# A change to a kernel

A Trainium2 kernel in raw Bass for eight cores. Each change is traced through the code before it is run; then its result is given, and at the end why.

## The inputs

From the reference program:

~~~python
kernel_name = 'mk_recurrent_d2_jaxref_r8_1193d6'
~~~

The reference program's inputs, by name, type and shape, before any split over the cores:

~~~text
L0_attn_x: float32 [2, 1024, 128]
L0_attn_wq: float32 [128, 128]
L0_attn_wk: float32 [128, 128]
L0_attn_wv: float32 [128, 128]
L0_attn_wo: float32 [128, 128]
L0_ffn_w_gate: float32 [352, 128]
L0_ffn_w_up: float32 [352, 128]
L0_ffn_w_down: float32 [128, 352]
L1_attn_w_qkvb: float32 [3088, 128]
L1_attn_w_o: float32 [128, 1024]
L1_attn_ln_g: float32 [128]
L1_attn_ln_b: float32 [128]
L1_ffn_Wr: float32 [128, 4]
L1_ffn_br: float32 [4]
L1_ffn_W1: float32 [4, 128, 512]
L1_ffn_b1: float32 [4, 512]
L1_ffn_W2: float32 [4, 512, 128]
L1_ffn_b2: float32 [4, 128]
~~~

## The kernel

This version passes the check below. Parts that the changes do not touch are left out, as marked.

~~~python
import concourse.bass as bass
from concourse import mybir
from contextlib import ExitStack
CORES = 8
P = 128
SEQS, SEQ, D = 2, 1024, 128
BLOCKS = SEQ // P
HALF = SEQ // 2
HB = BLOCKS // 2
CHUNKS = 4
CHUNK_TILES = [[(i, t) for i in (2 * n, 2 * n + 1) for t in range(SEQS)] for n in range(CHUNKS)]
DVE_TILES = (2, 1, 1, 0)
HEADS, DH = 16, 64
HD = HEADS * DH
FF0 = 352
BLK = 16
EXPERTS, FF1, TOPK = 4, 512, 2
FT = FF1 // P
NF = EXPERTS * FT
SMALL = HEADS + EXPERTS
NB = 3 * HD + SMALL
EPS = 1e-5
SCALE0 = float(D) ** -0.5
SCALE1 = float(DH) ** -0.5
def recurrent_d2_kernel(nc, x, w_attn0, w_gate_up, w_down, rope, w_qkvb, w_o, rows, w1, b1, w2, b2, out):
    fp32 = mybir.dt.float32
    i32 = mybir.dt.int32
    ALU = mybir.AluOpType
    ACT = mybir.ActivationFunctionType
    X_AX = mybir.AxisListType.X
    EXPONENT = 0x7F800000
    MAGIC = 1.5 * 2.0 ** 22
    ctx = ExitStack()
    with ctx:
        def sb(name, shape, dt=fp32):
            return ctx.enter_context(nc.sbuf_tensor(name, shape, dt))
        def pb(name, shape):
            return ctx.enter_context(nc.psum_tensor(name, shape, fp32))
        def sem(name):
            return ctx.enter_context(nc.semaphore(name))
        X = sb("X", [P, BLOCKS, SEQS, D])
        XN_ROPE = sb("XN_ROPE", [P, 4 * SEQ])
        XNT = sb("XNT", [P, SEQS, BLOCKS, P])
        KCS = sb("KCS", [P, 2, SEQS, SEQ])
        PRT = sb("PRT", [P, 2, SEQS, SEQ])
        XN = XN_ROPE[:, 0:2 * SEQ].rearrange("p (i t d) -> p i t d", i=BLOCKS, t=SEQS)
        ROPE = XN_ROPE[:, 2 * SEQ:4 * SEQ].rearrange("p (m s) -> p m s", m=2)
        KC, KS = KCS[:, 0, :, :], KCS[:, 1, :, :]
        PR, PT = PRT[:, 0, :, :], PRT[:, 1, :, :]
        WA = sb("WA", [P, 6, D])
        WVO = sb("WVO", [P, D])
        WGU_ALL = sb("WGU", [P, 2 * 3 * D])
        WGU = WGU_ALL[:, :].rearrange("p (n c k) -> p n c k", n=2, c=3)
        WD = sb("WD", [P, FF0])
        WGUT = sb("WGUT", [P, 2, FF0])
        WDT = sb("WDT", [P, 3, D])
        WB = sb("WB", [P, NB])
        W1 = sb("W1", [P, EXPERTS * FF1])
        WO = sb("WO", [P, HD // P, D])
        ROWS = sb("ROWS", [P, 2 * D + EXPERTS])
# ... lines 61 to 65 left out
        lower = sb("lower", [P, EXPERTS, EXPERTS])
        minus_half = sb("minus_half", [P, 4])
        table = sb("table", [P, 1])
# ... lines 69 to 73 left out
        QP = sb("QP", [P, 2, 2, SEQS, P])
        QR = sb("QR", [P, 2, SEQS, P])
        KRAW = sb("KRAW", [P, 2, SEQS, 2 * P])
        xq = sb("xq", [P, SEQS * D])
        xqT = sb("xqT", [P, SEQS, P])
        def quant_buffers(name, width):
            return [sb(f"{name}_{part}", [P, n]) for part, n in
                    (("amax", width // BLK), ("scale", width // BLK), ("twice", width // BLK), ("inv", width // BLK), ("exp", width))]
# ... lines 82 to 90 left out
        AT = sb("AT", [P, SEQS, P])
# ... lines 92 to 100 left out
        rstd1 = sb("rstd1", [P, SEQS])
        x1n = sb("x1n", [P, SEQS, D])
        x1T = sb("x1T", [P, SEQS, P])
        sm = sb("sm", [P, SEQS, SMALL])
        tb = sb("tb", [P, SEQS, HEADS])
        sig = sb("sig", [P, SEQS, HEADS])
        lg = sb("lg", [P, SEQS, EXPERTS])
        lmax = sb("lmax", [P, SEQS])
        ls = sb("ls", [P, SEQS, EXPERTS])
        lexp = sb("lexp", [P, SEQS, EXPERTS])
        gt = sb("gt", [P, SEQS, EXPERTS, EXPERTS])
        eq = sb("eq", [P, SEQS, EXPERTS, EXPERTS])
        rank = sb("rank", [P, SEQS, EXPERTS])
# ... lines 114 to 116 left out
        EX = XN_ROPE[:, :].rearrange("p (n c) -> p n c", n=4)
        F = KCS[:, :, :, :].rearrange("p m t s -> p (m t) s")
        PD = PRT[:, :, :, :].rearrange("p m t s -> p (m t) s")
        fs = sb("fs", [P, 4, HEADS])
        rs = sb("rs", [P, 4, HEADS])
        rr = sb("rr", [P, 4, HEADS])
        dots = sb("dots", [P, 4, HEADS])
        nd = sb("nd", [P, 4, HEADS])
        zz = sb("zz", [P, 3, HEADS])
        rz = sb("rz", [P, 3, HEADS])
        cc = sb("cc", [P, 10, HEADS])
        OX = sb("OX", [P, HD])
        OV = WB[:, 0:2 * HD].rearrange("p (t c) -> p t c", t=SEQS)
        OT = XNT
        hT = sb("hT", [P, 4, SEQS * P])
        HT_SLOTS = [hT[:, k, :] for k in range(4)] + [KRAW[:, k // 2, k % 2, :] for k in range(4)]
# ... lines 133 to 142 left out
        R0 = pb("R0", [P, 1024])
        R1 = pb("R1", [P, 1024])
        HH = pb("HH", [P, 1024])
        YY = pb("YY", [P, 1024])
        XT_SLOTS = (R0[:, 0:512], R0[:, 512:1024], R1[:, 0:512], R1[:, 512:1024])
        K_SLOTS = (HH[:, 512:1024], YY[:, 0:512], R0[:, 0:512], R0[:, 512:1024])
        S_SLOTS = (R1, HH)
        HQ_SLOTS = (YY[:, 512:1024], R0[:, 512:1024])
        GU_SLOTS = (YY, R0)
        QK_SLOTS = (R1, R0, HH, R1)
        V_SLOTS = (YY, R0)
        DOWN = (YY[:, 0:D], HH[:, 512:512 + D])
        X1T_SLOTS = (R0[:, 0:P], HH[:, 2 * P:3 * P])
        SM = R0[:, 768:768 + SEQS * SMALL]
        H = [HH[:, 0:256], HH[:, 512:768], R1[:, 0:256], R1[:, 512:768]] + [HH[:, f % 2 * 512:f % 2 * 512 + 256] for f in range(4, NF)]
        Y = [R1[:, k * 256:(k + 1) * 256] for k in range(EXPERTS)]
        OT_SLOTS = (HH, YY)
        WO_SLOTS = (R0[:, 0:D], R0[:, 512:512 + D])
# ... lines 161 to 164 left out
        wo_in, b2_in, rows_in = sem("wo_in"), sem("b2_in"), sem("rows_in")
        ident_zeroed, const_ready = sem("ident_zeroed"), sem("const_ready")
        dve_step = sem("dve_step")
# ... lines 168 to 183 left out
        hqT_done, hqT_copied, down_done, down_tanh = sem("hqT_done"), sem("hqT_copied"), sem("down_done"), sem("down_tanh")
        x1_ready, var1_ready, rstd1_ready, x1n_ready = sem("x1_ready"), sem("var1_ready"), sem("rstd1_ready"), sem("x1n_ready")
        x1T_done, x1T_ready = sem("x1T_done"), sem("x1T_ready")
        small_done, small_copied, beta_tanh = sem("small_done"), sem("small_copied"), sem("beta_tanh")
        logits_ready, lexp_ready, gates_ready = sem("logits_ready"), sem("lexp_ready"), sem("gates_ready")
        qk_done, qk_relu, qk_exp, feat_ready = sem("qk_done"), sem("qk_relu"), sem("qk_exp"), sem("feat_ready")
        prod_ready = sem("prod_ready")
        v_done = sem("v_done")
        o0_ready, v1_read, o1_ready = sem("o0_ready"), sem("v1_read"), sem("o1_ready")
# ... lines 193 to 199 left out
        def by_head(ap):
            return ap.rearrange("p (h d) -> p h d", d=DH)
        def by_seq(ap):
            return ap.rearrange("p (t k) -> p t k", t=SEQS)
        def flat(ap):
            return ap.rearrange("p t d -> p (t d)")
        @block.sync
        def _(sp):
# ... lines 208 to 211 left out
            sp.dma_start(WD[:, :], w_down).then_inc(wd_in, 16)
            sp.dma_start(WB[:, :], w_qkvb).then_inc(wb_in, 16)
            sp.dma_start(W1[:, :].rearrange("p (e f) -> p e f", e=EXPERTS), w1.rearrange("e d f -> d e f")).then_inc(w1_in, 16)
            sp.dma_start(ROWS[:, :], rows).then_inc(rows_in, 16)
            sp.dma_start(B1[:, :], b1).then_inc(b1_in, 16)
            sp.dma_start(B2[:, :], b2).then_inc(b2_in, 16)
# ... lines 218 to 224 left out
        def _(pool):
            gp = nc.gpsimd
            gp.memset(ident[:, :], 0.0).then_inc(ident_zeroed, 1)
            gp.memset(minus_half[:, :], -0.5).then_inc(const_ready, 1)
            gp.memset(lower[:, :, :], 0.0).then_inc(const_ready, 1)
            pool.wait_ge(ident_zeroed, 1)
            gp.affine_select(out=ident[:, :], in_=ident[:, :], compare_op=ALU.not_equal, fill=1.0, base=0,
                             pattern=[[-1, P]], channel_multiplier=1).then_inc(const_ready, 1)
            pool.wait_ge(const_ready, 3)
            for e in range(1, EXPERTS):
                gp.memset(lower[:, e, 0:e], 1.0).then_inc(const_ready, 1)
            def chunk_rstd(n):
                cols = slice(4 * n, 4 * n + 4)
                pool.wait_ge(var_ready, n + 1)
                gp.tensor_tensor(rstd[:, cols], ve[:, cols], minus_half[:, :], ALU.pow).then_inc(rstd_ready, 1)
            for n in range(CHUNKS):
                chunk_rstd(n)
            def fp4_scaled(w, q, b, inv_ready, mult):
                pool.wait_ge(inv_ready, 1)
                blocked = w.rearrange("p (n k) -> p n k", k=BLK)
                gp.tensor_tensor(blocked, blocked, q[3][:, b].unsqueeze(2).broadcast_to([P, b.stop - b.start, BLK]),
                                 ALU.mult).then_inc(mult, 1)
            def fp4_rounded(w, q, b, exp_ready, step, done):
                blocked = w.rearrange("p (n k) -> p n k", k=BLK)
                e = q[4][:, b.start * BLK:b.stop * BLK]
                pool.wait_ge(exp_ready, 1)
                gp.tensor_tensor(w, w, e, ALU.add).then_inc(step, 1)
                pool.wait_ge(step, 1)
                gp.tensor_tensor(w, w, e, ALU.subtract).then_inc(step, 1)
                pool.wait_ge(step, 2)
                gp.tensor_tensor(blocked, blocked, q[1][:, b].unsqueeze(2).broadcast_to([P, b.stop - b.start, BLK]),
                                 ALU.mult).then_inc(done, 1)
# ... lines 257 to 261 left out
            def sine(n):
                cols = slice(2 * n * P, 2 * n * P + 2 * P)
                pool.wait_ge(k_copied, n + 1)
                pool.wait_ge(rope_in[0], 16)
                gp.tensor_tensor(KS[:, :, cols], KRAW[:, n, :, :], ROPE[:, 1, cols].unsqueeze(1).broadcast_to([P, SEQS, 2 * P]),
                                 ALU.mult).then_inc(ks_ready, 1)
# ... lines 268 to 276 left out
            def product(n, f0, f1):
                pool.wait_ge(feat_ready, max(f0, f1) + 1)
                gp.tensor_tensor(PD[:, n, :], F[:, f0, :], F[:, f1, :], ALU.mult).then_inc(prod_ready, 1)
# ... lines 280 to 283 left out
            def rstd_out(t):
                pool.wait_ge(var2_ready, t + 1)
                gp.tensor_tensor(rstd2[:, t:t + 1], ve2[:, t:t + 1], minus_half[:, 0:1], ALU.pow).then_inc(rstd2_ready, 1)
# ... lines 287 to 289 left out
        def _(act):
# ... lines 291 to 297 left out
            def normalise(n):
                act.wait_ge(nmr_ready, n + 1)
                for i, t in CHUNK_TILES[n][DVE_TILES[n]:]:
                    col = 2 * i + t
                    sc.activation(XN[:, i, t, :], X[:, i, t, :], ACT.Identity, bias=nmr[:, col:col + 1],
                                  scale=rstd[:, col:col + 1]).then_inc(xn_act, 1)
            def copy_xnT(n):
                act.wait_ge(xnT_done, n + 1)
                sc.activation(XNT[:, :, 2 * n:2 * n + 2, :], XT_SLOTS[n].rearrange("p (t i k) -> p t i k", t=SEQS, i=2),
                              ACT.Copy).then_inc(xnT_ready, 1)
            def copy_keys(n):
                act.wait_ge(k_done, n + 1)
                sc.activation(KRAW[:, n, :, :], by_seq(K_SLOTS[n]), ACT.Copy).then_inc(k_copied, 1)
# ... lines 311 to 327 left out
            def gate(t):
                act.wait_ge(gu_done, t + 1)
                sc.activation(tg[:, t, :], GU_SLOTS[t][:, 0:FF0], ACT.Tanh, scale=0.5).then_inc(gate_tanh, 1)
            def exp_scores(t, h):
                act.wait_ge(nmax_ready, t + 1)
                sc.activation(PR[:, t, h * HALF:h * HALF + HALF], S_SLOTS[t][:, h * 512:h * 512 + 512], ACT.Exp,
                              bias=nmax[:, t:t + 1], scale=SCALE0, accum_out=rsum[:, t, h:h + 1]).then_inc(p_ready, 1)
            def copy_pT(t):
                act.wait_ge(pT_done, 2 * t + 1)
                sc.activation(PT[:, t, 0:HALF], S_SLOTS[t][:, 0:512], ACT.Copy).then_inc(pT_copied, 1)
            def copy_at(t):
                act.wait_ge(at_done, t + 1)
                sc.activation(AT[:, t, :], S_SLOTS[t][:, 0:P], ACT.Copy).then_inc(at_copied, 1)
            def copy_pT1(t):
                act.wait_ge(pT_done, 2 * t + 2)
                sc.activation(PT[:, t, HALF:SEQ], S_SLOTS[t][:, 512:1024], ACT.Copy).then_inc(pT_copied, 1)
            gate(0)
            gate(1)
            def copy_hidden(t):
                act.wait_ge(hqT_done, t + 1)
                sc.activation(hqT[:, 0:2, t, :], HQ_SLOTS[t][:, 0:2 * P].rearrange("p (c k) -> p c k", c=2), ACT.Copy).then_inc(hqT_copied, 1)
                sc.activation(hqT[0:96, 2, t, :], HQ_SLOTS[t][0:96, 2 * P:3 * P], ACT.Copy).then_inc(hqT_copied, 1)
            def tanh_down(t):
                act.wait_ge(down_done, t + 1)
                sc.activation(td[:, t, :], DOWN[t], ACT.Tanh, scale=0.5).then_inc(down_tanh, 1)
            def copy_x1T(t):
                act.wait_ge(x1T_done, t + 1)
                sc.activation(x1T[:, t, :], X1T_SLOTS[t], ACT.Copy).then_inc(x1T_ready, 1)
            exp_scores(0, 0)
            exp_scores(0, 1)
            copy_pT(0)
            copy_pT1(0)
            act.wait_ge(wdT_done, 1)
            sc.activation(WDT[:, 0:2, :].rearrange("p c d -> p (c d)"), YY[:, D:3 * D], ACT.Copy).then_inc(wdT_copied, 1)
            sc.activation(WDT[0:96, 2, :], YY[0:96, 3 * D:4 * D], ACT.Copy).then_inc(wdT_copied, 1)
            exp_scores(1, 0)
            exp_scores(1, 1)
# ... lines 365 to 373 left out
            def relu(n):
                act.wait_ge(qk_done, n + 1)
                sc.activation(EX[:, n, :], QK_SLOTS[n][:, :], ACT.Relu, scale=-1.0).then_inc(qk_relu, 1)
            def exp(n):
                act.wait_ge(qk_relu, n + 1)
                sc.activation(EX[:, n, :], EX[:, n, :], ACT.Exp, scale=-1.0).then_inc(qk_exp, 1)
            relu(0)
            exp(0)
# ... lines 382 to 384 left out
            relu(2)
            exp(2)
            act.wait_ge(small_done, 1)
            sc.activation(sm[:, :, :].rearrange("p t c -> p (t c)"), SM, ACT.Copy).then_inc(small_copied, 1)
            relu(3)
            act.wait_ge(small_copied, 1)
            sc.activation(tb[:, :, :], sm[:, :, 0:HEADS], ACT.Tanh, scale=0.5).then_inc(beta_tanh, 1)
            exp(3)
            act.wait_ge(logits_ready, 1)
            sc.activation(lexp[:, :, :], ls[:, :, :], ACT.Exp).then_inc(lexp_ready, 1)
            sc.activation(table[:, :], minus_half[:, 0:1], ACT.Gelu)
            act.wait_ge(b1_in, 16)
            def copy_oT(t, half):
                act.wait_ge(oT_done, 2 * t + half + 1)
                sc.activation(OT[:, t, 4 * half:4 * half + 4, :].rearrange("p c k -> p (c k)"),
                              OT_SLOTS[t][:, half * 512:half * 512 + 512], ACT.Copy).then_inc(oT_copied, 1)
            for f in range(NF):
                act.wait_ge(mlp1_done, f + 1)
                if f >= 8:
                    act.wait_ge(mlp2_done, f // FT - 1)
                sc.activation(HT_SLOTS[f % 8], H[f], ACT.Gelu, bias=B1[:, f:f + 1]).then_inc(hT_ready, 1)
            act.wait_ge(gwT_done, 1)
            sc.activation(gwT[:, :, :], by_seq(HH[0:EXPERTS, 0:256]), ACT.Copy).then_inc(gwT_copied, 1)
            act.wait_ge(bias_done, 1)
            sc.activation(mo[:, 1, :, :], by_seq(HH[:, 512:768]), ACT.Copy).then_inc(bias_copied, 1)
            for t in range(SEQS):
                for half in range(2):
                    copy_oT(t, half)
            act.wait_ge(moe_summed, 1)
            sc.activation(tm[:, :, :], mo[:, 1, :, :], ACT.Tanh).then_inc(moe_tanh, 1)
        @block.vector
        def _(dve):
            v = nc.vector
            steps = [0]
            def mark(ins):
                steps[0] += 1
                ins.then_inc(dve_step, 1)
                return steps[0]
            def need(step):
                dve.wait_ge(dve_step, step)
            def link(ins):
                need(mark(ins))
            def blocks(ap):
                return ap.rearrange("p (n k) -> p n k", k=BLK)
            def one_statistic(col):
                return v.bn_stats(st[:, col, :], X[:, col // 2, col % 2, :])
            def statistics(n):
                dve.wait_ge(x_in[n], 16)
                for col in range(4 * n, 4 * n + 4):
                    last = one_statistic(col)
                return mark(last)
            def moments(n, step):
                need(step)
                for col in range(4 * n, 4 * n + 4):
                    last = v.bn_aggr(mv[:, col, :], st[:, col, :])
                link(last)
                v.tensor_scalar(ve[:, 4 * n:4 * n + 4], mv[:, 4 * n:4 * n + 4, 1], EPS, None, ALU.add).then_inc(var_ready, 1)
            def normalise(n):
                dve.wait_ge(rstd_ready, n + 1)
                cols = slice(4 * n, 4 * n + 4)
                v.scalar_tensor_tensor(nmr[:, cols], mv[:, cols, 0], -1.0, rstd[:, cols], ALU.mult, ALU.mult).then_inc(nmr_ready, 1)
                for i, t in CHUNK_TILES[n][:DVE_TILES[n]]:
                    col = 2 * i + t
                    v.tensor_scalar(XN[:, i, t, :], X[:, i, t, :], mv[:, col, 0:1], rstd[:, col:col + 1],
                                    ALU.subtract, ALU.mult).then_inc(xn_dve, 1)
            def block_max(q, src, b):
                return v.tensor_reduce(q[0][:, b], blocks(src), axis=X_AX, op=ALU.max, apply_absolute_value=True)
            def block_scale(q, b):
                return v.tensor_scalar(q[1][:, b], q[0][:, b], 1.0 / 6.0, 1e-12, ALU.mult, ALU.max)
            def block_inverse(q, b):
                return v.reciprocal(q[3][:, b], q[1][:, b])
            def times(q, part, dst, src, b):
                n = b.stop - b.start
                return v.tensor_tensor(blocks(dst), blocks(src), q[part][:, b].unsqueeze(2).broadcast_to([P, n, BLK]), ALU.mult)
            def exponent(q, src, e):
                return v.tensor_scalar(q[4][:, e].bitcast(i32), src.bitcast(i32), EXPONENT, None, ALU.bitwise_and)
            def magic(q, e):
                return v.tensor_scalar(q[4][:, e], q[4][:, e], 1.0, MAGIC, ALU.max, ALU.mult)
            def round_up(q, a, e):
                return v.tensor_tensor(a, a, q[4][:, e], ALU.add)
            def round_off(q, a, e):
                return v.tensor_tensor(a, a, q[4][:, e], ALU.subtract)
# ... lines 467 to 503 left out
            Q = HH[:, 0:512].rearrange("p (m t k) -> p m t k", m=2, t=SEQS)
# ... lines 505 to 523 left out
            def chunk(n):
                return slice(2 * n * P, 2 * n * P + 2 * P)
            def of_chunk(n, source, table, dst):
                dve.wait_ge(k_copied if n < 2 else k_done, n + 1)
                dve.wait_ge(rope_in[n // 2], 16)
                v.tensor_tensor(dst[:, :, chunk(n)], source, ROPE[:, table, chunk(n)].unsqueeze(1).broadcast_to([P, SEQS, 2 * P]),
                                ALU.mult).then_inc(kc_ready, 1)
            def cosine(n):
                of_chunk(n, KRAW[:, n, :, :] if n < 2 else by_seq(K_SLOTS[n]), 0, KC)
            def sine(n):
                of_chunk(n, by_seq(K_SLOTS[n]), 1, KS)
# ... lines 535 to 565 left out
            def half_max(t, h):
                dve.wait_ge(scores_done, 2 * h + t + 1)
                return mark(v.tensor_reduce(smax[:, t, h:h + 1], S_SLOTS[t][:, h * 512:h * 512 + 512], axis=X_AX, op=ALU.max))
            def row_max(t, step):
                need(step)
                v.tensor_scalar(nmax[:, t:t + 1], smax[:, t, 0:1], smax[:, t, 1:2], -SCALE0, ALU.max, ALU.mult).then_inc(nmax_ready, 1)
# ... lines 572 to 577 left out
            def silu(t):
                dve.wait_ge(gate_tanh, t + 1)
                return mark(v.scalar_tensor_tensor(sg[:, t, :], tg[:, t, :], 1.0, GU_SLOTS[t][:, 0:FF0], ALU.add, ALU.mult))
            def times_up(t):
                v.tensor_tensor(sg[:, t, :], sg[:, t, :], GU_SLOTS[t][:, 512:512 + FF0], ALU.mult).then_inc(h_read, 1)
            nb = FF0 // BLK
            b, e = [slice(t * nb, t * nb + nb) for t in range(SEQS)], [slice(t * FF0, t * FF0 + FF0) for t in range(SEQS)]
            def half_scales(t):
                ins = v.tensor_scalar(q_h[2][:, b[t]], q_h[0][:, b[t]], 1.0 / 6.0, 2e-12, ALU.mult, ALU.max)
                step = mark(ins)
                v.tensor_scalar(q_h[1][:, b[t]], q_h[0][:, b[t]], 0.5 / 6.0, 1e-12, ALU.mult, ALU.max)
                return step
            def half_inverse(t):
                return v.reciprocal(q_h[3][:, b[t]], q_h[2][:, b[t]])
# ... lines 592 to 625 left out
            def ffn_gated(t):
                dve.wait_ge(down_tanh, t + 1)
                return mark(v.scalar_tensor_tensor(g0[:, t, :], td[:, t, :], 1.0, DOWN[t], ALU.add, ALU.mult))
            def attention_gated(t):
                dve.wait_ge(s_done, t + 1)
                return mark(v.scalar_tensor_tensor(g0[:, t, :], S_SLOTS[t][:, P:2 * P], rinv[:, t:t + 1], g0[:, t, :], ALU.mult, ALU.mult))
            def residual(t):
                v.scalar_tensor_tensor(x1[:, t, :], g0[:, t, :], 0.5, X[:, 0, t, :], ALU.mult, ALU.add).then_inc(x1_ready, 1)
            def variance(t):
                dve.wait_ge(x1_ready, t + 1)
                link(v.bn_stats(st1[:, t, :], x1[:, t, :]))
                link(v.bn_aggr(mv1[:, t, :], st1[:, t, :]))
                v.tensor_scalar(ve1[:, t:t + 1], mv1[:, t, 1:2], EPS, None, ALU.add).then_inc(var1_ready, 1)
            def normalise1(t):
                dve.wait_ge(rstd1_ready, t + 1)
                v.tensor_scalar(x1n[:, t, :], x1[:, t, :], mv1[:, t, 0:1], rstd1[:, t:t + 1], ALU.subtract,
                                ALU.mult).then_inc(x1n_ready, 1)
# ... lines 643 to 668 left out
            def features(n):
                dve.wait_ge(qk_exp, n + 1)
                v.scalar_tensor_tensor(F[:, n, :], QK_SLOTS[n][:, :], 0.0, EX[:, n, :], ALU.max, ALU.add).then_inc(feat_ready, 1)
            def sum_features(n):
                dve.wait_ge(feat_ready, n + 1)
                return mark(v.tensor_reduce(fs[:, n, :], by_head(F[:, n, :]), axis=X_AX, op=ALU.add))
            def dot(n, k):
                dve.wait_ge(prod_ready, k)
                return mark(v.tensor_reduce(dots[:, n, :], by_head(PD[:, n, :]), axis=X_AX, op=ALU.add))
            def weigh(dst, values, coef):
                return v.tensor_tensor(by_head(dst), by_head(values),
                                       cc[:, coef, :].unsqueeze(2).broadcast_to([P, HEADS, DH]), ALU.mult)
            features(0)
            s0 = sum_features(0)
            features(1)
            s1 = sum_features(1)
            features(2)
            dve.wait_ge(small_copied, 1)
            dve.wait_ge(rows_in, 16)
            link(v.tensor_tensor(lg[:, :, :], sm[:, :, HEADS:SMALL],
                                 ROWS[:, 2 * D:].unsqueeze(1).broadcast_to([P, SEQS, EXPERTS]), ALU.add))
            link(v.tensor_reduce(lmax[:, :], lg[:, :, :], axis=X_AX, op=ALU.max))
            v.tensor_tensor(ls[:, :, :], lg[:, :, :], lmax[:, :].unsqueeze(2).broadcast_to([P, SEQS, EXPERTS]),
                            ALU.subtract).then_inc(logits_ready, 1)
            full = [P, SEQS, EXPERTS, EXPERTS]
            other = lg[:, :, :].unsqueeze(2).broadcast_to(full)
            theirs = lg[:, :, :].unsqueeze(3).broadcast_to(full)
            dve.wait_ge(const_ready, 6)
            v.tensor_tensor(gt[:, :, :, :], other, theirs, ALU.is_gt)
            link(v.tensor_tensor(eq[:, :, :, :], other, theirs, ALU.is_equal))
            link(v.tensor_tensor(eq[:, :, :, :], eq[:, :, :, :], lower[:, :, :].unsqueeze(1).broadcast_to(full), ALU.mult))
            k = mark(v.tensor_tensor(gt[:, :, :, :], gt[:, :, :, :], eq[:, :, :, :], ALU.add))
            features(3)
            need(k)
            k = mark(v.tensor_reduce(rank[:, :, :], gt[:, :, :, :], axis=X_AX, op=ALU.add))
            s2 = sum_features(2)
            s3 = sum_features(3)
            need(s3)
            ks = mark(v.reciprocal(rs[:, :, :], fs[:, :, :]))
            d0 = dot(0, 1)
            d1 = dot(1, 2)
            d3 = dot(3, 3)
            dve.wait_ge(beta_tanh, 1)
            kb = mark(v.tensor_scalar(sig[:, :, :], tb[:, :, :], 0.5, 0.5, ALU.mult, ALU.add))
            need(ks)
            v.tensor_tensor(rr[:, 1:3, :], rs[:, 1:3, :], rs[:, 2:4, :], ALU.mult)
            v.tensor_tensor(rr[:, 0, :], rs[:, 0, :], rs[:, 1, :], ALU.mult)
            ks = mark(v.tensor_tensor(rr[:, 3, :], rs[:, 1, :], rs[:, 3, :], ALU.mult))
            dve.wait_ge(lexp_ready, 1)
            need(k)
            k = mark(v.scalar_tensor_tensor(wsel[:, :, :], rank[:, :, :], float(TOPK), lexp[:, :, :], ALU.is_lt, ALU.mult))
            need(ks)
            ks = mark(v.tensor_tensor(nd[:, 0:2, :], dots[:, 0:2, :], rr[:, 0:2, :], ALU.mult))
            need(k)
            k = mark(v.tensor_reduce(wsum[:, :], wsel[:, :, :], axis=X_AX, op=ALU.add))
            need(ks)
            ks = mark(v.tensor_scalar(zz[:, 0, :], nd[:, 0, :], EPS, None, ALU.add))
            need(k)
            k = mark(v.reciprocal(wsum[:, :], wsum[:, :]))
            need(ks)
            ks = mark(v.reciprocal(rz[:, 0, :], zz[:, 0, :]))
            need(k)
            v.scalar_tensor_tensor(gw[:, :, :], wsel[:, :, :], 0.5, wsum[:, :].unsqueeze(2).broadcast_to([P, SEQS, EXPERTS]),
                                   ALU.mult, ALU.mult).then_inc(gates_ready, 1)
            need(ks)
            link(v.scalar_tensor_tensor(cc[:, 9, :], sig[:, 0, :], SCALE1 / (1 + EPS), rz[:, 0, :], ALU.mult, ALU.mult))
            d2 = dot(2, 4)
            ks = mark(v.tensor_tensor(cc[:, 0, :], cc[:, 9, :], nd[:, 0, :], ALU.mult))
            need(d2)
            k = mark(v.tensor_tensor(nd[:, 2:4, :], dots[:, 2:4, :], rr[:, 2:4, :], ALU.mult))
            need(ks)
            dve.wait_ge(v_done, 1)
            weigh(OV[:, 0, :], V_SLOTS[0][:, :], 0).then_inc(o0_ready, 1)
            need(k)
            k = mark(v.tensor_scalar(zz[:, 1, :], nd[:, 3, :], EPS, None, ALU.add))
            d1 = mark(v.scalar_tensor_tensor(zz[:, 2, :], nd[:, 1, :], EPS, nd[:, 2, :], ALU.add, ALU.add))
            v.tensor_tensor(cc[:, 4, :], sig[:, 1, :], nd[:, 2, :], ALU.mult)
            need(d1)
            k = mark(v.reciprocal(rz[:, 1:3, :], zz[:, 1:3, :]))
            need(k)
            k = mark(v.tensor_tensor(cc[:, 3, :], nd[:, 3, :], rz[:, 1, :], ALU.mult))
            v.scalar_tensor_tensor(cc[:, 8, :], sig[:, 0, :], SCALE1 / (1 + EPS), rz[:, 2, :], ALU.mult, ALU.mult)
            need(k)
            k = mark(v.tensor_tensor(cc[:, 5, :], cc[:, 4, :], cc[:, 3, :], ALU.mult))
            need(k)
            d1 = mark(v.scalar_tensor_tensor(cc[:, 1, :], cc[:, 5, :], SCALE1, rz[:, 2, :], ALU.mult, ALU.mult))
            k = mark(v.tensor_tensor(cc[:, 6, :], cc[:, 5, :], cc[:, 3, :], ALU.mult))
            need(d1)
            dve.wait_ge(v_done, 2)
            weigh(OV[:, 1, :], V_SLOTS[1][:, :], 1).then_inc(v1_read, 1)
            need(k)
            link(v.tensor_tensor(cc[:, 7, :], nd[:, 1, :], cc[:, 6, :], ALU.subtract))
            link(v.tensor_tensor(cc[:, 2, :], cc[:, 7, :], cc[:, 8, :], ALU.mult))
            k = mark(weigh(OX[:, :], V_SLOTS[0][:, :], 2))
            need(k)
            dve.wait_ge(v1_read, 1)
            for half in range(2):
                cols = slice(half * 512, half * 512 + 512)
                v.tensor_tensor(OV[:, 1, cols], OV[:, 1, cols], OX[:, cols], ALU.add).then_inc(o1_ready, 1)
            def weigh_expert(ex):
                for t in range(SEQS):
                    y = Y[ex][:, t * D:(t + 1) * D]
                    ins = v.scalar_tensor_tensor(mo[:, ex % 2, t, :], y, gw[:, t, ex:ex + 1], mo[:, (ex + 1) % 2, t, :],
                                                 ALU.mult, ALU.add)
                return ins
            dve.wait_ge(gates_ready, 1)
            dve.wait_ge(bias_copied, 1)
            for ex in range(EXPERTS):
# ... lines 777 to 779 left out
                else:
                    weigh_expert(ex).then_inc(moe_summed, 1)
            def attended(t):
                dve.wait_ge(wo_done, t + 1)
                return mark(v.tensor_tensor(y1[:, t, :], WO_SLOTS[t], x1n[:, t, :], ALU.add))
            def statistic2(t):
                return mark(v.bn_stats(st2[:, t, :], y1[:, t, :]))
            def moments2(t):
                return mark(v.bn_aggr(mv2[:, t, :], st2[:, t, :]))
            def variance2(t):
                v.tensor_scalar(ve2[:, t:t + 1], mv2[:, t, 1:2], EPS, None, ALU.add).then_inc(var2_ready, 1)
            def centred(t):
                return mark(v.scalar_tensor_tensor(yn[:, t, :], y1[:, t, :], mv2[:, t, 0:1], gscale[:, t, :], ALU.subtract, ALU.mult))
            def result(t):
                dve.wait_ge(rstd2_ready, t + 1)
                v.scalar_tensor_tensor(OUT[:, t, :], yn[:, t, :], rstd2[:, t:t + 1], gbias[:, t, :], ALU.mult, ALU.add).then_inc(out_ready, 1)
            need(attended(0))
            need(statistic2(0))
            need(moments2(0))
            variance2(0)
            dve.wait_ge(moe_tanh, 1)
            link(v.scalar_tensor_tensor(gm[:, :, :], tm[:, :, :], 1.0, mo[:, 1, :, :], ALU.add, ALU.mult))
            kg = mark(v.tensor_tensor(gscale[:, :, :], gm[:, :, :], ROWS[:, 0:D].unsqueeze(1).broadcast_to([P, SEQS, D]), ALU.mult))
            kb = mark(v.tensor_tensor(gbias[:, :, :], gm[:, :, :], ROWS[:, D:2 * D].unsqueeze(1).broadcast_to([P, SEQS, D]), ALU.mult))
            ky = attended(1)
            need(kg)
            kc = centred(0)
            need(ky)
            ky = statistic2(1)
            need(kb)
            kb = mark(v.tensor_tensor(gbias[:, :, :], gbias[:, :, :], x1[:, :, :], ALU.add))
            need(ky)
            need(moments2(1))
            variance2(1)
            need(kc)
            need(kb)
            result(0)
            need(centred(1))
            result(1)
        @block.tensor
        def _(pe):
            mm = nc.tensor.matmul
            tr = nc.tensor.transpose
            pe.wait_ge(const_ready, 3)
            for _ in range(22):
                tr(YY[:, 512:512 + P], ident[:, :], ident[:, :])
            def transpose_xn(n):
                for tile in range(4):
                    i, t = tile // 2, tile % 2
                    before = sum(DVE_TILES[:n])
                    if tile < DVE_TILES[n]:
                        pe.wait_ge(xn_dve, before + tile + 1)
                    else:
                        pe.wait_ge(xn_act, 4 * n - before + tile - DVE_TILES[n] + 1)
                    last = tr(XT_SLOTS[n][:, (2 * t + i) * P:(2 * t + i + 1) * P], XN[:, 2 * n + i, t, :], ident[:, :])
                last.then_inc(xnT_done, 1)
            def keys(n):
                pe.wait_ge(xnT_ready, n + 1)
                mm(K_SLOTS[n], WA[:, 2, :], XNT[:, :, 2 * n:2 * n + 2, :], start=True, stop=True).then_inc(k_done, 1)
            transpose_xn(0)
            pe.wait_ge(wa_in, 16)
# ... lines 841 to 845 left out
            transpose_xn(1)
            mm(YY[:, 896:1024], WA[:, 4, :], WA[:, 5, :], start=True, stop=True).then_inc(wvo_done, 1)
            keys(1)
            transpose_xn(2)
# ... lines 850 to 857 left out
            def scores(h, t):
                pe.wait_ge(qr_ready, 2)
                pe.wait_ge(kc_ready, (2, 6)[h])
                if h == 0:
                    pe.wait_ge(ks_ready, 2)
                cols = slice(h * HALF, h * HALF + HALF)
                mm(S_SLOTS[t][:, h * 512:h * 512 + 512], QR[:, 0, t, :], KC[:, t, cols], start=True, stop=False)
                mm(S_SLOTS[t][:, h * 512:h * 512 + 512], QR[:, 1, t, :], KS[:, t, cols], start=False, stop=True).then_inc(scores_done, 1)
            def transpose_gate_up(n):
                pe.wait_ge((wgate_quant, wup_quant)[n], 1)
                for c in range(3):
                    w = min(P, FF0 - c * P)
                    last = tr(YY[:, n * 512 + c * P:n * 512 + c * P + w], WGU[0:w, n, c, :], ident[0:w, 0:w])
                last.then_inc(wguT_done, 1)
            def gate_up(t):
                for n in range(2):
                    last = mm(GU_SLOTS[t][:, n * 512:n * 512 + FF0], xqT[:, t, :], WGUT[:, n, :], start=True, stop=True)
                last.then_inc(gu_done, 1)
# ... lines 876 to 885 left out
            def transpose_p(t, h):
                pe.wait_ge(p_ready, 2 * t + h + 1)
                for i in range(HB):
                    last = tr(S_SLOTS[t][:, h * 512 + i * P:h * 512 + (i + 1) * P],
                              PR[:, t, h * HALF + i * P:h * HALF + (i + 1) * P], ident[:, :])
                last.then_inc(pT_done, 1)
            def attend(t):
                for i in range(BLOCKS):
                    if i % HB == 0:
                        pe.wait_ge(pT_copied, 2 * t + i // HB + 1)
                    last = mm(S_SLOTS[t][:, 0:P], XN[:, i, t, :], PT[:, t, i * P:(i + 1) * P], start=i == 0, stop=i == BLOCKS - 1)
                last.then_inc(at_done, 1)
            def attention_out(t):
                pe.wait_ge(at_copied, t + 1)
                mm(S_SLOTS[t][:, P:2 * P], AT[:, t, :], WVO[:, :], start=True, stop=True).then_inc(s_done, 1)
            def transpose_hidden(t):
                pe.wait_ge(hq_ready, t + 1)
                for n in range(3):
                    w = min(P, FF0 - n * P)
                    last = tr(HQ_SLOTS[t][0:w, n * P:(n + 1) * P], sg[:, t, n * P:n * P + w], ident[:, :])
                last.then_inc(hqT_done, 1)
            def down(t):
                pe.wait_ge(hqT_copied, 2 * t + 2)
                for n in range(3):
                    w = min(P, FF0 - n * P)
                    last = mm(DOWN[t], hqT[0:w, n, t, :], WDT[0:w, n, :], start=n == 0, stop=n == 2)
                last.then_inc(down_done, 1)
            def transpose_x1n(t):
                pe.wait_ge(x1n_ready, t + 1)
                tr(X1T_SLOTS[t], x1n[:, t, :], ident[:, :]).then_inc(x1T_done, 1)
            def transpose_w_down():
                pe.wait_ge(wd_quant, 1)
                pe.wait_ge(h_read, 1)
                for c in range(3):
                    w = min(P, FF0 - c * P)
                    last = tr(YY[0:w, (c + 1) * D:(c + 2) * D], WD[:, c * P:c * P + w], ident[:, :])
                last.then_inc(wdT_done, 1)
            def project(t, col, R, m):
                return mm(R[:, m * 512:m * 512 + 512], x1T[:, t, :], WB[:, col + m * 512:col + m * 512 + 512], start=True, stop=True)
# ... lines 925 to 943 left out
            project(0, HD, QK_SLOTS[1], 0)
            project(0, HD, QK_SLOTS[1], 1).then_inc(qk_done, 1)
            def values(t, half):
                return project(t, 2 * HD, V_SLOTS[t], half)
            values(0, 0)
            transpose_x1n(1)
            values(0, 1).then_inc(v_done, 1)
            pe.wait_ge(x1T_ready, 2)
            project(1, 0, QK_SLOTS[2], 0)
            project(1, 0, QK_SLOTS[2], 1).then_inc(qk_done, 1)
            pe.wait_ge(feat_ready, 1)
            project(1, HD, QK_SLOTS[3], 0)
            project(1, HD, QK_SLOTS[3], 1).then_inc(qk_done, 1)
            pe.wait_ge(feat_ready, 2)
            for t in range(SEQS):
                last = mm(SM[:, t * SMALL:(t + 1) * SMALL], x1T[:, t, :], WB[:, 3 * HD:], start=True, stop=True)
            last.then_inc(small_done, 1)
            values(1, 0)
            pe.wait_ge(small_copied, 1)
            values(1, 1).then_inc(v_done, 1)
            def mlp1(f):
                if f < 4:
                    pe.wait_ge(feat_ready, (3, 3, 4, 4)[f])
                else:
                    pe.wait_ge(hT_ready, f - 3 if f < 6 else f - 1)
                mm(H[f], W1[:, f * P:(f + 1) * P], x1T[:, :, :].rearrange("p t k -> p (t k)"),
                   start=True, stop=True).then_inc(mlp1_done, 1)
            def mlp2(ex, quarter):
                t, half = quarter // 2, quarter % 2
                y = Y[ex][:, t * D:(t + 1) * D]
                first = ex * FT + half * FT // 2
                for f in range(first, first + FT // 2):
                    pe.wait_ge(hT_ready, max(f + 1, 4))
                    last = mm(y, HT_SLOTS[f % 8][:, t * P:(t + 1) * P], W2[:, f, :], start=f == ex * FT, stop=f == (ex + 1) * FT - 1)
                if quarter == 3:
                    last.then_inc(mlp2_done, 1)
            def moe(f0, f1):
                for f in range(f0, f1):
                    if f < NF:
                        mlp1(f)
                    if f > FT:
                        mlp2((f - FT - 1) // FT, (f - FT - 1) % FT)
            def transpose_heads(t):
                for n in range(HD // P):
                    if t == 0:
                        pe.wait_ge(o0_ready, 1)
                    else:
                        pe.wait_ge(o1_ready, n // 4 + 1)
                    last = tr(OT_SLOTS[t][:, n * P:(n + 1) * P], OV[:, t, n * P:(n + 1) * P], ident[:, :])
                    if n % 4 == 3:
                        last.then_inc(oT_done, 1)
            def heads_out(t):
                pe.wait_ge(oT_copied, 2 * t + 2)
                for n in range(HD // P):
                    last = mm(WO_SLOTS[t], OT[:, t, n, :], WO[:, n, :], start=n == 0, stop=n == HD // P - 1)
                last.then_inc(wo_done, 1)
# ... lines 1000 to 1022 left out
def kernel(**inputs):
# ... lines 1024 to 1048 left out
    for core in range(CORES):
# ... lines 1050 to 1053 left out
    args = [nc.dram_tensor(f"in_{name}", maps[0][f"in_{name}"].shape, mybir.dt.from_np(maps[0][f"in_{name}"].dtype),
                           kind="ExternalInput").ap() for name in order]
    args.append(nc.dram_tensor("out_dram", (P, SEQS, D), mybir.dt.float32, kind="ExternalOutput").ap())
# ... lines 1057 to 1061 left out
~~~

## The check

Each version is built for the chip and then run in the instruction-level simulator with its race detector on. The run must end, and the outputs must be finite and agree with the reference within bounds. A version can fail by a data race, a semaphore race, a deadlock, NaN or inf, wrong values, a read of memory that it has not written, or a refusal by the build. The simulator fills memory that was never written with NaN and refuses most reads of bytes that still belong to an earlier tile. The race detector takes semaphore waits and drains, with what follows from them, as order. Queue order serves between TensorE's matmuls and transposes, except in the row-tile case below; on another engine it does not order a compute instruction's write after an earlier compute instruction's read, whatever the distance. It also counts as data races, when nothing orders them, two engines on one PSUM bank and 32-partition quadrant, reads included; two matmuls from different row tiles of one tiling mode into one bank and quadrant; and two Pool instructions in which different Q7 cores both read or both write the same 16 partitions, the cores being counted from each operand's start partition. A wait on an engine's compute instruction covers its earlier compute instructions. Most reads of SBUF or PSUM bytes last written under another tensor's name are refused, padding included.

## Change 1, to the kernel above

~~~diff
--- before.py
+++ after.py
@@ -101,12 +101,10 @@
         rstd1 = sb("rstd1", [P, SEQS])
         x1n = sb("x1n", [P, SEQS, D])
         x1T = sb("x1T", [P, SEQS, P])
-        sm = sb("sm", [P, SEQS, SMALL])
         tb = sb("tb", [P, SEQS, HEADS])
         sig = sb("sig", [P, SEQS, HEADS])
-        lg = sb("lg", [P, SEQS, EXPERTS])
-        lmax = sb("lmax", [P, SEQS])
-        ls = sb("ls", [P, SEQS, EXPERTS])
+        nlg = sb("nlg", [P, SEQS, EXPERTS])
+        nlmax = sb("nlmax", [P, SEQS])
         lexp = sb("lexp", [P, SEQS, EXPERTS])
         gt = sb("gt", [P, SEQS, EXPERTS, EXPERTS])
         eq = sb("eq", [P, SEQS, EXPERTS, EXPERTS])
@@ -153,7 +151,7 @@
         V_SLOTS = (YY, R0)
         DOWN = (YY[:, 0:D], HH[:, 512:512 + D])
         X1T_SLOTS = (R0[:, 0:P], HH[:, 2 * P:3 * P])
-        SM = R0[:, 768:768 + SEQS * SMALL]
+        SM = R0[:, 768:768 + SEQS * SMALL].rearrange("p (t c) -> p t c", t=SEQS)
         H = [HH[:, 0:256], HH[:, 512:768], R1[:, 0:256], R1[:, 512:768]] + [HH[:, f % 2 * 512:f % 2 * 512 + 256] for f in range(4, NF)]
         Y = [R1[:, k * 256:(k + 1) * 256] for k in range(EXPERTS)]
         OT_SLOTS = (HH, YY)
@@ -184,7 +182,7 @@
         hqT_done, hqT_copied, down_done, down_tanh = sem("hqT_done"), sem("hqT_copied"), sem("down_done"), sem("down_tanh")
         x1_ready, var1_ready, rstd1_ready, x1n_ready = sem("x1_ready"), sem("var1_ready"), sem("rstd1_ready"), sem("x1n_ready")
         x1T_done, x1T_ready = sem("x1T_done"), sem("x1T_ready")
-        small_done, small_copied, beta_tanh = sem("small_done"), sem("small_copied"), sem("beta_tanh")
+        small_done, beta_tanh, logits_read = sem("small_done"), sem("beta_tanh"), sem("logits_read")
         logits_ready, lexp_ready, gates_ready = sem("logits_ready"), sem("lexp_ready"), sem("gates_ready")
         qk_done, qk_relu, qk_exp, feat_ready = sem("qk_done"), sem("qk_relu"), sem("qk_exp"), sem("feat_ready")
         prod_ready = sem("prod_ready")
@@ -385,14 +383,12 @@
             relu(2)
             exp(2)
             act.wait_ge(small_done, 1)
-            sc.activation(sm[:, :, :].rearrange("p t c -> p (t c)"), SM, ACT.Copy).then_inc(small_copied, 1)
+            sc.activation(tb[:, :, :], SM[:, :, 0:HEADS], ACT.Tanh, scale=0.5).then_inc(beta_tanh, 1)
             relu(3)
-            act.wait_ge(small_copied, 1)
-            sc.activation(tb[:, :, :], sm[:, :, 0:HEADS], ACT.Tanh, scale=0.5).then_inc(beta_tanh, 1)
             exp(3)
             act.wait_ge(logits_ready, 1)
-            sc.activation(lexp[:, :, :], ls[:, :, :], ACT.Exp).then_inc(lexp_ready, 1)
-            sc.activation(table[:, :], minus_half[:, 0:1], ACT.Gelu)
+            for t in range(SEQS):
+                sc.activation(lexp[:, t, :], nlg[:, t, :], ACT.Exp, bias=nlmax[:, t:t + 1], scale=-1.0).then_inc(lexp_ready, 1)
             act.wait_ge(b1_in, 16)
             def copy_oT(t, half):
                 act.wait_ge(oT_done, 2 * t + half + 1)
@@ -682,25 +678,18 @@
             s0 = sum_features(0)
             features(1)
             s1 = sum_features(1)
+            dve.wait_ge(small_done, 1)
+            dve.wait_ge(beta_tanh, 1)
+            dve.wait_ge(rows_in, 16)
+            v.scalar_tensor_tensor(nlg[:, :, :], SM[:, :, HEADS:SMALL], -1.0, ROWS[:, 2 * D:].unsqueeze(1).broadcast_to([P, SEQS, EXPERTS]),
+                                   ALU.mult, ALU.subtract).then_inc(logits_read, 1)
+            dve.wait_ge(logits_read, 1)
+            v.tensor_reduce(nlmax[:, :], nlg[:, :, :], axis=X_AX, op=ALU.min).then_inc(logits_ready, 1)
             features(2)
-            dve.wait_ge(small_copied, 1)
-            dve.wait_ge(rows_in, 16)
-            link(v.tensor_tensor(lg[:, :, :], sm[:, :, HEADS:SMALL],
-                                 ROWS[:, 2 * D:].unsqueeze(1).broadcast_to([P, SEQS, EXPERTS]), ALU.add))
-            link(v.tensor_reduce(lmax[:, :], lg[:, :, :], axis=X_AX, op=ALU.max))
-            v.tensor_tensor(ls[:, :, :], lg[:, :, :], lmax[:, :].unsqueeze(2).broadcast_to([P, SEQS, EXPERTS]),
-                            ALU.subtract).then_inc(logits_ready, 1)
             full = [P, SEQS, EXPERTS, EXPERTS]
-            other = lg[:, :, :].unsqueeze(2).broadcast_to(full)
-            theirs = lg[:, :, :].unsqueeze(3).broadcast_to(full)
-            dve.wait_ge(const_ready, 6)
-            v.tensor_tensor(gt[:, :, :, :], other, theirs, ALU.is_gt)
-            link(v.tensor_tensor(eq[:, :, :, :], other, theirs, ALU.is_equal))
-            link(v.tensor_tensor(eq[:, :, :, :], eq[:, :, :, :], lower[:, :, :].unsqueeze(1).broadcast_to(full), ALU.mult))
-            k = mark(v.tensor_tensor(gt[:, :, :, :], gt[:, :, :, :], eq[:, :, :, :], ALU.add))
+            other = nlg[:, :, :].unsqueeze(2).broadcast_to(full)
+            theirs = nlg[:, :, :].unsqueeze(3).broadcast_to(full)
             features(3)
-            need(k)
-            k = mark(v.tensor_reduce(rank[:, :, :], gt[:, :, :, :], axis=X_AX, op=ALU.add))
             s2 = sum_features(2)
             s3 = sum_features(3)
             need(s3)
@@ -708,58 +697,62 @@
             d0 = dot(0, 1)
             d1 = dot(1, 2)
             d3 = dot(3, 3)
-            dve.wait_ge(beta_tanh, 1)
-            kb = mark(v.tensor_scalar(sig[:, :, :], tb[:, :, :], 0.5, 0.5, ALU.mult, ALU.add))
             need(ks)
             v.tensor_tensor(rr[:, 1:3, :], rs[:, 1:3, :], rs[:, 2:4, :], ALU.mult)
             v.tensor_tensor(rr[:, 0, :], rs[:, 0, :], rs[:, 1, :], ALU.mult)
             ks = mark(v.tensor_tensor(rr[:, 3, :], rs[:, 1, :], rs[:, 3, :], ALU.mult))
-            dve.wait_ge(lexp_ready, 1)
-            need(k)
+            dve.wait_ge(beta_tanh, 1)
+            kb = mark(v.tensor_scalar(sig[:, :, :], tb[:, :, :], 0.5, 0.5, ALU.mult, ALU.add))
+            d2 = dot(2, 4)
+            dve.wait_ge(const_ready, 6)
+            v.tensor_tensor(gt[:, :, :, :], other, theirs, ALU.is_lt)
+            k = mark(v.tensor_tensor(eq[:, :, :, :], other, theirs, ALU.is_equal))
+            need(d2)
+            kn = mark(v.tensor_tensor(nd[:, :, :], dots[:, :, :], rr[:, :, :], ALU.mult))
+            need(k)
+            k = mark(v.tensor_tensor(eq[:, :, :, :], eq[:, :, :, :], lower[:, :, :].unsqueeze(1).broadcast_to(full), ALU.mult))
+            need(kn)
+            v.tensor_scalar(zz[:, 0, :], nd[:, 0, :], EPS, None, ALU.add)
+            v.tensor_scalar(zz[:, 1, :], nd[:, 3, :], EPS, None, ALU.add)
+            kz = mark(v.scalar_tensor_tensor(zz[:, 2, :], nd[:, 1, :], EPS, nd[:, 2, :], ALU.add, ALU.add))
+            need(k)
+            k = mark(v.tensor_tensor(gt[:, :, :, :], gt[:, :, :, :], eq[:, :, :, :], ALU.add))
+            need(kz)
+            kz = mark(v.reciprocal(rz[:, :, :], zz[:, :, :]))
+            need(k)
+            k = mark(v.tensor_reduce(rank[:, :, :], gt[:, :, :, :], axis=X_AX, op=ALU.add))
+            k4 = mark(v.tensor_tensor(cc[:, 4, :], sig[:, 1, :], nd[:, 2, :], ALU.mult))
+            need(kz)
+            k9 = mark(v.scalar_tensor_tensor(cc[:, 9, :], sig[:, 0, :], SCALE1 / (1 + EPS), rz[:, 0, :], ALU.mult, ALU.mult))
+            k3 = mark(v.tensor_tensor(cc[:, 3, :], nd[:, 3, :], rz[:, 1, :], ALU.mult))
+            k8 = mark(v.scalar_tensor_tensor(cc[:, 8, :], sig[:, 0, :], SCALE1 / (1 + EPS), rz[:, 2, :], ALU.mult, ALU.mult))
+            need(k9)
+            k0 = mark(v.tensor_tensor(cc[:, 0, :], cc[:, 9, :], nd[:, 0, :], ALU.mult))
+            need(k3)
+            k5 = mark(v.tensor_tensor(cc[:, 5, :], cc[:, 4, :], cc[:, 3, :], ALU.mult))
+            need(k0)
+            dve.wait_ge(v_done, 1)
+            weigh(OV[:, 0, :], V_SLOTS[0][:, :], 0).then_inc(o0_ready, 1)
+            dve.wait_ge(lexp_ready, 2)
             k = mark(v.scalar_tensor_tensor(wsel[:, :, :], rank[:, :, :], float(TOPK), lexp[:, :, :], ALU.is_lt, ALU.mult))
-            need(ks)
-            ks = mark(v.tensor_tensor(nd[:, 0:2, :], dots[:, 0:2, :], rr[:, 0:2, :], ALU.mult))
+            need(k5)
+            k1 = mark(v.scalar_tensor_tensor(cc[:, 1, :], cc[:, 5, :], SCALE1, rz[:, 2, :], ALU.mult, ALU.mult))
+            k6 = mark(v.tensor_tensor(cc[:, 6, :], cc[:, 5, :], cc[:, 3, :], ALU.mult))
             need(k)
             k = mark(v.tensor_reduce(wsum[:, :], wsel[:, :, :], axis=X_AX, op=ALU.add))
-            need(ks)
-            ks = mark(v.tensor_scalar(zz[:, 0, :], nd[:, 0, :], EPS, None, ALU.add))
+            need(k6)
+            k7 = mark(v.tensor_tensor(cc[:, 7, :], nd[:, 1, :], cc[:, 6, :], ALU.subtract))
             need(k)
             k = mark(v.reciprocal(wsum[:, :], wsum[:, :]))
-            need(ks)
-            ks = mark(v.reciprocal(rz[:, 0, :], zz[:, 0, :]))
+            need(k7)
+            k2 = mark(v.tensor_tensor(cc[:, 2, :], cc[:, 7, :], cc[:, 8, :], ALU.mult))
             need(k)
             v.scalar_tensor_tensor(gw[:, :, :], wsel[:, :, :], 0.5, wsum[:, :].unsqueeze(2).broadcast_to([P, SEQS, EXPERTS]),
                                    ALU.mult, ALU.mult).then_inc(gates_ready, 1)
-            need(ks)
-            link(v.scalar_tensor_tensor(cc[:, 9, :], sig[:, 0, :], SCALE1 / (1 + EPS), rz[:, 0, :], ALU.mult, ALU.mult))
-            d2 = dot(2, 4)
-            ks = mark(v.tensor_tensor(cc[:, 0, :], cc[:, 9, :], nd[:, 0, :], ALU.mult))
-            need(d2)
-            k = mark(v.tensor_tensor(nd[:, 2:4, :], dots[:, 2:4, :], rr[:, 2:4, :], ALU.mult))
-            need(ks)
-            dve.wait_ge(v_done, 1)
-            weigh(OV[:, 0, :], V_SLOTS[0][:, :], 0).then_inc(o0_ready, 1)
-            need(k)
-            k = mark(v.tensor_scalar(zz[:, 1, :], nd[:, 3, :], EPS, None, ALU.add))
-            d1 = mark(v.scalar_tensor_tensor(zz[:, 2, :], nd[:, 1, :], EPS, nd[:, 2, :], ALU.add, ALU.add))
-            v.tensor_tensor(cc[:, 4, :], sig[:, 1, :], nd[:, 2, :], ALU.mult)
-            need(d1)
-            k = mark(v.reciprocal(rz[:, 1:3, :], zz[:, 1:3, :]))
-            need(k)
-            k = mark(v.tensor_tensor(cc[:, 3, :], nd[:, 3, :], rz[:, 1, :], ALU.mult))
-            v.scalar_tensor_tensor(cc[:, 8, :], sig[:, 0, :], SCALE1 / (1 + EPS), rz[:, 2, :], ALU.mult, ALU.mult)
-            need(k)
-            k = mark(v.tensor_tensor(cc[:, 5, :], cc[:, 4, :], cc[:, 3, :], ALU.mult))
-            need(k)
-            d1 = mark(v.scalar_tensor_tensor(cc[:, 1, :], cc[:, 5, :], SCALE1, rz[:, 2, :], ALU.mult, ALU.mult))
-            k = mark(v.tensor_tensor(cc[:, 6, :], cc[:, 5, :], cc[:, 3, :], ALU.mult))
-            need(d1)
+            need(k2)
+            k = mark(weigh(OX[:, :], V_SLOTS[0][:, :], 2))
             dve.wait_ge(v_done, 2)
             weigh(OV[:, 1, :], V_SLOTS[1][:, :], 1).then_inc(v1_read, 1)
-            need(k)
-            link(v.tensor_tensor(cc[:, 7, :], nd[:, 1, :], cc[:, 6, :], ALU.subtract))
-            link(v.tensor_tensor(cc[:, 2, :], cc[:, 7, :], cc[:, 8, :], ALU.mult))
-            k = mark(weigh(OX[:, :], V_SLOTS[0][:, :], 2))
             need(k)
             dve.wait_ge(v1_read, 1)
             for half in range(2):
@@ -793,27 +786,28 @@
             def result(t):
                 dve.wait_ge(rstd2_ready, t + 1)
                 v.scalar_tensor_tensor(OUT[:, t, :], yn[:, t, :], rstd2[:, t:t + 1], gbias[:, t, :], ALU.mult, ALU.add).then_inc(out_ready, 1)
-            need(attended(0))
-            need(statistic2(0))
-            need(moments2(0))
-            variance2(0)
             dve.wait_ge(moe_tanh, 1)
             link(v.scalar_tensor_tensor(gm[:, :, :], tm[:, :, :], 1.0, mo[:, 1, :, :], ALU.add, ALU.mult))
             kg = mark(v.tensor_tensor(gscale[:, :, :], gm[:, :, :], ROWS[:, 0:D].unsqueeze(1).broadcast_to([P, SEQS, D]), ALU.mult))
             kb = mark(v.tensor_tensor(gbias[:, :, :], gm[:, :, :], ROWS[:, D:2 * D].unsqueeze(1).broadcast_to([P, SEQS, D]), ALU.mult))
-            ky = attended(1)
-            need(kg)
-            kc = centred(0)
-            need(ky)
-            ky = statistic2(1)
+            ky = attended(0)
             need(kb)
             kb = mark(v.tensor_tensor(gbias[:, :, :], gbias[:, :, :], x1[:, :, :], ALU.add))
             need(ky)
-            need(moments2(1))
-            variance2(1)
+            need(statistic2(0))
+            need(moments2(0))
+            variance2(0)
+            need(kg)
+            kc = centred(0)
+            ky = attended(1)
+            need(ky)
+            ky = statistic2(1)
             need(kc)
             need(kb)
             result(0)
+            need(ky)
+            need(moments2(1))
+            variance2(1)
             need(centred(1))
             result(1)
         @block.tensor
@@ -956,10 +950,10 @@
             project(1, HD, QK_SLOTS[3], 1).then_inc(qk_done, 1)
             pe.wait_ge(feat_ready, 2)
             for t in range(SEQS):
-                last = mm(SM[:, t * SMALL:(t + 1) * SMALL], x1T[:, t, :], WB[:, 3 * HD:], start=True, stop=True)
+                last = mm(SM[:, t, :], x1T[:, t, :], WB[:, 3 * HD:], start=True, stop=True)
             last.then_inc(small_done, 1)
             values(1, 0)
-            pe.wait_ge(small_copied, 1)
+            pe.wait_ge(logits_read, 1)
             values(1, 1).then_inc(v_done, 1)
             def mlp1(f):
                 if f < 4:
~~~

### Trace

1. The diff, in order.
 - SBUF: `sm`, `lg`, `lmax`, `ls` go; `nlg` [128,2,4] and `nlmax` [128,2] come.
 - `SM` becomes a [128,2,20] view of `R0[:, 768:808]`, in R0's second bank.
 - Semaphores: `small_copied` goes, `logits_read` comes.
 - ACT: the copy of `SM` goes; `Tanh` reads `SM`; `lexp` is two `Exp` with bias `nlmax`; the Gelu on `table` goes.
 - DVE: `nlg`/`nlmax` are computed before `features(2)`; ranking, `nd`, `zz`, `rz`, `cc`, gates and `OX` are reordered.
 - DVE tail: the `moe_tanh` work moves before `attended(0)`; statistics are reordered.
 - PE: `mm(SM[:, t, :]...)`; `values(1, 1)` waits on `logits_read`.

2. Shapes and legality. SMALL = 16 + 4 = 20, so SM covers 40 columns, 768 to 807, and each `SM[:, t, :]` is 20 columns, as `WB[:, 3 * HD:]` is. The second matmul's start clears written-bits over the bank but, as the Trainium skill's PSUM page states, not data, so t=0's values remain. The `nlg` instruction has one PSUM input (`SM[:, :, HEADS:SMALL]`) and one SBUF input (ROWS broadcast), which that page allows. ACT's Tanh reading PSUM is legal, and `nlmax[:, t:t + 1]` is a [128,1] bias. SBUF falls slightly.

3. Are the values the same? `nlg` = SM·(-1) − ROWS = −logits; the reduce takes the min over four, giving −max. `Exp` with scale −1 and bias `nlmax` gives exp(logit − max). `other < theirs` on negated logits equals the former `other > theirs`; equality and `lower` are untouched. The arithmetic matches.

4. Do ACT, DVE and PE collide in R0's second bank? PE writes SM after `feat_ready` 2, so `features(1)` has finished reading R0; `last.then_inc(small_done, 1)`. ACT waits `small_done`, reads, increments `beta_tanh`. DVE waits both `small_done` and `beta_tanh` before its read, so its read cannot meet ACT's. PE meanwhile runs `values(1, 0)` in R0[0:512], another bank. `values(1, 1)` waits `logits_read` 1, raised by the DVE read, itself after the Tanh. All three accesses are chained.

5. Can the earlier DVE wait deadlock? DVE blocks after `features(1)` and needs `beta_tanh`. ACT reaches Tanh after `relu(2)`/`exp(2)`, needing `qk_done` 3. PE gives `qk_done` 3 after `x1T_ready` 2, then `qk_done` 4 after `feat_ready` 1, then SM after `feat_ready` 2. Both feature counts precede the DVE wait. ACT lines 382 to 384 and DVE lines 643 to 668 are left out; the printed chain needs nothing from `features(2)`. PE's first wait for `feat_ready` 3 is `mlp1(0)`, after these. `logits_ready` is raised before `features(2)`, so ACT's later wait closes too. No cycle is found.

6. Is `nlg` complete for its readers? `dve.wait_ge(logits_read, 1)` stands before the reduce, so the reduce, and later `gt` and `eq`, read finished bytes. ACT's wait on `logits_ready` covers the earlier `nlg` as well as `nlmax`.

7. DVE chain to the first `weigh`. `dot(2, 4)` needs `prod_ready` 4, which Pool reaches from feature counts up to 4, all raised before. The Pool call order is left out but unchanged. `need(d2)` exceeds the marks of rr, `sig` and the other dots, so `nd` reads finished `dots` and `rr`. `gt` has no mark, but `eq`'s mark follows it. `need(k)` precedes eq·lower; the next `need(k)` precedes the in-place gt add; the next precedes rank. `need(kn)` guards all three zz rows, and `need(kz)` guards rz. zz1 = nd3+EPS and zz2 = nd1+EPS+nd2 are the earlier formulas.

8. Is `cc[:, 4, :]` ready for `cc[:, 5, :]`? Only `need(k9)` and `need(k3)` lie between. k4 is marked before k9 and `dve_step` counts every mark, so reaching k9 includes k4. `need(k3)` covers cc3; `need(k0)` covers cc0 before `weigh(OV[:, 0, :])`.

9. Does `wsel` read `rank` without a wait? No `need` names rank's k there. Rank's mark precedes k9, though, and `need(k9)` has passed. `lexp_ready` 2 matches the two increments of the `for t` loop.

10. Remaining gates and coefficients. `need(k5)` guards cc1 and cc6; `need(k)` wsel before the sum; `need(k6)` cc7; `need(k)` the in-place reciprocal; `need(k7)` cc2, with k8 already below k9's successor k0; `need(k)` guards gw. `need(k2)` covers cc2 and the older k1 for the later weigh by cc1. `gates_ready` now follows `v_done` 1, which PE raises before SM, so no circle forms.

11. OX now precedes OV1. It reads YY; the printed later PE write there is `transpose_heads(1)`, gated by `o1_ready`, raised after `need(k)` for OX. OV1 reads R0 after `v_done` 2, and `v1_read` still follows that read. OV[:, 0] overwrites the query weights only after `features(2)` proved `qk_done` 3, and OV[:, 1] the key weights after `features(3)` proved `qk_done` 4.

12. The tail. DVE now waits `moe_tanh` first; ACT raises it after `copy_oT` and `moe_summed`, both independent of `attended`. The PE tail, lines 1000 to 1022, is left out; the WO matmuls use separate banks of R0, and no printed line makes them need `attended(0)`. `need(kb)` precedes the gbias addition; `need(ky)`, then stats and moments with their own needs, precede variance. `need(kg)` precedes centred(0). Result(0) has kc, kb and `rstd2_ready` 1. Pool's first rstd needs only `var2_ready` 1, so holding variance2(1) until after result(0) blocks nothing. moments2(1) follows ky; centred(1) follows its moments; result(1) waits for 2.

13. Write after read on DVE: in-place writes of eq, gt, wsum and gbias follow completed producers, and nd, zz, rz, cc and OX rows are each written once. The removed Gelu wrote only `table`, with no printed reader. Its Gelu activations remain, and the Trainium skill says the compiler places table loads.

14. Weighing: no fault was met. The riskiest new access is the direct ACT and DVE reading of SM's bank beside PE's overwrite; `dve.wait_ge(beta_tanh, 1)` together with `pe.wait_ge(logits_read, 1)` closes it. The residue is the omitted lines. The forecast is a pass.

Verdict before the run: it passes the check (chance of passing: 90 in 100).

### Result

The version passed the check. It also gave the right result on a Trainium2 chip.

## Why change 1 passed

A near version failed with a data race:

~~~text
RaceCondition: Single-core race (core 0)
READ(cc) without proper synchronization with prior op WRITE(cc) which is DVE instruction #164, but this READ is only synchronized with DVE instructions through #163.
Prior Instruction I-594 : DVE TensorTensor wait:S[dve_step]>=85 out=[dt.float32@cc_set+80:[[160, 128], [1, 16]]] in=[dt.float32@cc_set+64:[[160, 128], [1, 16]], dt.float32@cc_set+48:[[160, 128], [1, 16]]] op=AluOpType.mult  update:S[dve_step]++1
[cut]
~~~

From that version to this one:

~~~diff
--- before.py
+++ after.py
@@ -736,4 +736,5 @@
             dve.wait_ge(lexp_ready, 2)
             k = mark(v.scalar_tensor_tensor(wsel[:, :, :], rank[:, :, :], float(TOPK), lexp[:, :, :], ALU.is_lt, ALU.mult))
+            need(k5)
             k1 = mark(v.scalar_tensor_tensor(cc[:, 1, :], cc[:, 5, :], SCALE1, rz[:, 2, :], ALU.mult, ALU.mult))
             k6 = mark(v.tensor_tensor(cc[:, 6, :], cc[:, 5, :], cc[:, 3, :], ALU.mult))
~~~

The easiest place to break was the reordered coefficient chain, where one DVE instruction reads what another has just written. `k5` marks the write of `cc[:, 5, :]`. After it come `need(k0)`, the weigh into `OV[:, 0, :]`, `dve.wait_ge(lexp_ready, 2)` and the `wsel` instruction, and then cc1 and cc6 read `cc[:, 5, :]`. `need(k0)` does not cover the write, because `k0` is marked before `k5`. The line that does is `need(k5)`.

The near version lacks only that line. Its message names I-594, a TensorTensor that multiplies cc_set+64 by cc_set+48 into cc_set+80. With 16 heads per row these are rows 4, 3 and 5, so I-594 is the cc5 write, DVE instruction #164. The later READ(cc) was ordered only through #163. The reader's id is cut; it is likely the cc1 instruction, the first after the write to read that row.

The rule, from the message and the stated check, is that queue order on DVE does not make a write visible to a later read. The Trainium skill's VectorE page agrees: the drain does not make a same-engine read-after-write safe, and a semaphore does. The near version on a chip: not run.

The trace in hindsight. The forecast was right. Step 10 decided it with "`need(k5)` guards cc1 and cc6", the very line the near version lacks, though the step gave it one clause and step 14 ranked the SM bank as the riskiest access instead.

Step 10's "k8 already below k9's successor k0" is loosely worded but not false. The marks run k9, k3, k8, k0, and k0 belongs to the instruction that reads cc9; k8 is below k0 and `need(k0)` has passed.

Step 8 is false in "Only `need(k9)` and `need(k3)` lie between": `need(kz)` lies there too, but kz is marked before k4, so it does not cover cc4. The conclusion holds, since `need(k9)` covers k4.

Steps 5, 7 and 12 rested partly on left-out lines, and the run settles those doubts for the simulator. The reported chip run gave the right result.

To carry over. When a change reorders dependent Vector instructions under one counted semaphore, match each read to a wait at or above its producer's mark; a later-placed wait for an earlier mark does not cover it.
